# A change to a kernel

A Trainium2 kernel in raw Bass for eight cores. Each change is traced through the code before it is run; then its result is given, and at the end why.

## The inputs

From the reference program:

~~~python
kernel_name = 'mk_adaln_d1_jaxref_1024_29e85e'
def setup_inputs(seed: int = 0):
    np.random.seed(seed)
    _w = jnp.asarray
    def _L0_attn_setup():
        import jax, jax.numpy as jnp
        import numpy as np
        B, S, D_IN, D_H = (8, 2048, 1024, 1024)
        LR = 0.01
        key = jax.random.key(seed)
        ks = jax.random.split(key, 6)
        return {'in_seq': jax.random.normal(ks[0], (B, S, D_IN), jnp.float32), 'theta_K': jax.random.normal(ks[1], (D_H, D_IN), jnp.float32) * 0.02, 'theta_V': jax.random.normal(ks[2], (D_H, D_IN), jnp.float32) * 0.02, 'theta_Q': jax.random.normal(ks[3], (D_H, D_IN), jnp.float32) * 0.02, 'W0': jax.random.normal(ks[4], (D_H, D_H), jnp.float32) * 0.02, 'b0': jnp.zeros((D_H,), jnp.float32)}
    _L0_attn_in = _L0_attn_setup()
    def _L0_ffn_setup():
        import jax, jax.numpy as jnp
        import numpy as np
        TOP_K = 2
        key = jax.random.key(seed)
        ks = jax.random.split(key, 8)
        B, S, H, F, E = (1, 1024, 1024, 1024, 8)
        Fs = 2 * F
        s = lambda k, shape, scale: jax.random.normal(k, shape, dtype=jnp.float32) * scale
        return {'x': s(ks[0], (B, S, H), 1.0), 'router_w': s(ks[1], (H, E), 0.02), 'gate_w': s(ks[2], (E, H, F), 0.02), 'up_w': s(ks[3], (E, H, F), 0.02), 'down_w': s(ks[4], (E, F, H), 0.02), 'shared_gate_w': s(ks[5], (H, Fs), 0.02), 'shared_up_w': s(ks[6], (H, Fs), 0.02), 'shared_down_w': s(ks[7], (Fs, H), 0.02)}
    _L0_ffn_in = _L0_ffn_setup()
    _L0_c = _w((lambda *s: np.random.randn(*s).astype(np.float32) * 0.05)(4, 1024))
    _L0_wmod = _w((lambda *s: np.random.randn(*s).astype(np.float32) * 0.05)(1024, 6 * 1024) * (1024 ** -0.5))
    _d = {
        "L0_attn_in_seq": _L0_attn_in["in_seq"],
        "L0_attn_theta_K": _L0_attn_in["theta_K"],
        "L0_attn_theta_V": _L0_attn_in["theta_V"],
        "L0_attn_theta_Q": _L0_attn_in["theta_Q"],
        "L0_attn_W0": _L0_attn_in["W0"],
        "L0_attn_b0": _L0_attn_in["b0"],
        "L0_ffn_router_w": _L0_ffn_in["router_w"],
        "L0_ffn_gate_w": _L0_ffn_in["gate_w"],
        "L0_ffn_up_w": _L0_ffn_in["up_w"],
        "L0_ffn_down_w": _L0_ffn_in["down_w"],
        "L0_ffn_shared_gate_w": _L0_ffn_in["shared_gate_w"],
        "L0_ffn_shared_up_w": _L0_ffn_in["shared_up_w"],
        "L0_ffn_shared_down_w": _L0_ffn_in["shared_down_w"],
        "L0_c": _L0_c,
        "L0_wmod": _L0_wmod,
    }
    _x0 = _d["L0_attn_in_seq"]
    _d["L0_attn_in_seq"] = jax.random.normal(jax.random.fold_in(jax.random.key(seed), 1), (4, 4096, 1024), dtype=_x0.dtype)
    del _x0
    return _d
~~~

## The kernel

This version passes the check below. Parts that the changes do not touch are left out, as marked.

~~~python
import numpy as np
import ml_dtypes
from contextlib import ExitStack
import concourse.bass as bass
import concourse.mybir as mybir
from concourse.bass_utils import run_bass_kernel_spmd
F32 = mybir.dt.float32
BF16 = mybir.dt.bfloat16
U32 = mybir.dt.uint32
AF = mybir.ActivationFunctionType
ALU = mybir.AluOpType
AX = mybir.AxisListType
P = 128
D = 1024
DT = 8
LR = 0.01
EPS = 1e-5
STEP = 2 * LR / D
# ... lines 19 to 26 left out
def ap(t, offset, dims):
    return bass.AP(t, offset, dims)
class Chain:
    def __init__(self, eng, sem):
        self.eng, self.sem, self.n = eng, sem, 0
    def then(self, ins):
        ins.then_inc(self.sem, 1)
        self.n += 1
    def wait(self):
        self.eng.wait_ge(self.sem, self.n)
# ... lines 37 to 42 left out
def build_schedule(NPRE, NG):
    NS, NBK = NG // 2, (NG + 3) // 4
# ... lines 45 to 51 left out
    def norm_of(g):
        return [("ln", g), ("xn", g), ("x", g)]
    def update(s, dt):
        return [("u", s, dt), ("wa", s, dt), ("wc", s, dt)]
    out += [("gr", 0), ("kt", 0, 0), ("n", 0, 0), ("gr", 1), ("n", 0, 1), ("kt", 0, 1), ("n", 0, 2), ("vrow",)]
    if own(0):
        out += [("n", 0, 3), ("kt", 1, 0), ("n", 0, 4), ("kt", 1, 1), ("v", 0, 0, 0), ("n", 0, 5), ("v", 0, 0, 1)]
        out += [("n", 0, 6), ("v", 0, 0, 2), ("n", 1, 0), ("v", 0, 0, 3), ("n", 1, 1), ("qcol",)]
# ... lines 60 to 80 stand in the diff
        grad, fill = [[] for _ in range(2)], [[] for _ in range(DT)]
        def norm(g, i):
            (grad[1] if i < 2 else fill[i - 2]).append(("ln", g))
            fill[i - 1].append(("xn", g))
            fill[i].append(("x", g))
# ... lines 86 to 122 left out
        for i in range(8):
            if not own(0) and 1 <= s < 5 and i == 6:
                fill[i] += [("zero", s - 1)]
            if own(0) and s == 6:
                fill[i] += [("r5", i)]
            if own(0) and s == 7 and i < 4:
                fill[i] += [("r5", 8 + 2 * i), ("r5", 9 + 2 * i)]
        if own(0) and s == 7:
            fill[6] += [("bc", 5, 0)]
            fill[7] += [("bc", 5, 1)]
        if NPRE and s == 3:
            fill[5] += [("qcol",)]
# ... lines 135 to 157 stand in the diff
        elif own(s):
            if first:
                out += [("qg", s)]
            out += [("kw1", s, 0), ("g", s, 0), ("kw1", s, 1), ("sc", s), ("qw", s, 0), ("o", s, 0)] + grad[0]
            out += [("g", s, 1), ("qw", s, 1), ("o", s, 1)] + grad[1]
        else:
            out += [("kw1", s, 0), ("g", s, 0), ("kw1", s, 1), ("sc", s)]
            out += [("v", s + 1, 0, 0)] + grad[0] + [("g", s, 1), ("v", s + 1, 0, 1)] + grad[1]
        if last:
            break
        for dt in range(DT):
# ... lines 169 to 179 left out
            out += fill[dt]
# ... lines 181 to 184 left out
        out += [("kw", s + 1, et) for et in range(DT - 2, DT)]
    g = NG - 2
    out += [("l2a", g + 1), ("l2b", g), ("gu", 0), ("er", NS - 2), ("gu", 1), ("l2c", g), ("l2b", g + 1), ("gu", 2),
# ... lines 188 to 195 stand in the diff
        if step[2] < DT - 1:
            return []
        return ["p_rhs", "p_rhs", "e_rhs0", "e_rhs1"]
    if kind == "n":
        return ["p_n", "v_nB"] + (["a_nT"] if step[2] < 6 else [])
    return {
        "ln": ["v_var", "a_rstd"], "xn": ["v_xn"], "x": ["p_x", "a_x"], "k": ["p_k", "a_k"], "q": ["p_q", "a_q"],
        "gr": ["p_gr", "v_gr"], "qg": ["p_qg", "v_qg"],
        "kt": ["p_kt", "a_kt"], "sc": ["p_rhs", "p_rhs", "e_rhs0", "e_rhs1"], "g": ["p_g", "p_g", "e_G0", "e_G1"],
# ... lines 205 to 211 left out
def count_signals(sched):
    total, at = {}, {}
    for step in sched:
# ... lines 215 to 221 left out
def place_banks(SCHED, AT):
    bank, before, held = {}, {}, [[], []]
    n = 0
    for step in SCHED:
        kind = step[0]
        if kind in FREED_BY:
# ... lines 228 to 248 left out
        self.total, self.at = count_signals(self.sched)
        self.bank, self.before = place_banks(self.sched, self.at)
ROLES = (Role(0, SPLIT // P, 640), Role(SPLIT // P, (SEQ - SPLIT) // P, 512))
def build_program():
# ... lines 253 to 256 left out
    d_wmod = nc.dram_tensor("wmod", [D, 6 * D], F32, kind="ExternalInput")
# ... lines 258 to 269 left out
    d_zero = nc.dram_tensor("zero", [P, D], BF16, kind="ExternalInput")
# ... lines 271 to 281 left out
    with ExitStack() as octx:
        E = octx.enter_context
        def sem(name):
            return E(nc.semaphore(name))
        S = {name: sem(name) for name in sorted(set(ROLES[0].total) | set(ROLES[1].total))}
        ld_role = sem("ld_role")
        ld_const, ld_vb = sem("ld_const"), sem("ld_vb")
        ld_wm = [sem(f"ld_wm{i}") for i in range(MODS)]
        ld_row = [sem(f"ld_row{i}") for i in range(4)]
        ld_thV, ld_Qrw = (sem(n) for n in ("ld_thV", "ld_Qrw"))
        ld_w0, ld_thK = ([sem(f"ld_{n}{i}") for i in range(2)] for n in ("w0", "thK"))
        ld_x, ld_xp = [sem("ld_x0"), sem("ld_x1")], [sem(f"ld_xp{i}") for i in range(1, 4)]
        ld_xe = [sem("ld_xe0"), sem("ld_xe1")]
        st_x2, st_h2 = [sem("st_x2_0"), sem("st_x2_1")], [sem("st_h2_0"), sem("st_h2_1")]
        st_gb = sem("st_gb")
        ld_h2T = [sem(f"ld_h2T{i}") for i in range(3)]
        st_hx = [sem(f"st_hx{i}") for i in range(3)]
        ld_g = [sem("ld_g0"), sem("ld_g1")]
        ld_u = [sem("ld_u0"), sem("ld_u1")]
        ld_d = [sem("ld_d0"), sem("ld_d1")]
        ld_hx = sem("ld_hx")
        ld_x2 = [sem(f"ld_x2_{i}") for i in range(RING)]
        st_ring = [sem(f"st_ring{i}") for i in range(RING)]
        ld_yg = [sem(f"ld_yg{i}") for i in range(6)]
        ld_z = [sem(f"ld_z{i}") for i in range((OWN_MAX + 3) // 4)]
        st_out = sem("st_out")
        p_xT, p_g2, p_u2, p_y = (sem("p_" + n) for n in ("xT", "gate", "up", "y"))
        a_own, a_c, a_init, a_W0, a_xT, a_g2 = (sem("a_" + n) for n in ("own", "c", "init", "W0", "xT", "gate"))
# ... lines 310 to 316 stand in the diff
            return E(nc.sbuf_tensor(name, shape, dt))
        s_ident = T("s_ident", [P, P], BF16)
        s_role = T("s_role", [1, 1], U32)
# ... lines 320 to 337 left out
        with ExitStack() as xctx:
            xb = xctx.enter_context(nc.sbuf_tensor("xb", [P, D], F32))
        h2x = T("h2x", [P, 2 * D], BF16)
        with ExitStack() as actx:
            def TA(name, shape, dt):
                return actx.enter_context(nc.sbuf_tensor(name, shape, dt))
            thK = TA("s_thK", [P, DT * D], BF16)
            thQ = TA("s_thQ", [P, DT * D], BF16)
            hft, Kft, rowstg = [None, None], [None, None], [None, None]
            for y in range(2):
                with ExitStack() as rctx:
                    rowstg[y] = rctx.enter_context(nc.sbuf_tensor(f"rowstg{y}", [P, 2 * 2 * D], F32))
# ... lines 350 to 367 left out
            tmpo = TA("tmpo", [P, D], F32)
# ... lines 369 to 372 left out
            ga_bc = TA("ga_bc", [P, D], F32)
            cb_bc = TA("cb_bc", [P, D], F32)
            sb_bc = TA("sb_bc", [P, D], F32)
# ... lines 376 to 388 left out
            with ExitStack() as rctx:
                rowstg2 = rctx.enter_context(nc.sbuf_tensor("rowstg2", [P, 2 * D], F32))
# ... lines 391 to 398 left out
            xn = TA("xn", [P, D], BF16)
            silc = TA("silc", [P, DT], F32)
# ... lines 401 to 405 left out
        with ExitStack() as bctx:
            def TB(name, shape, dt):
                return bctx.enter_context(nc.sbuf_tensor(name, shape, dt))
            w0g = TB("w0g", [P, DT * D], BF16)
# ... lines 410 to 425 left out
        with ExitStack() as zctx:
            zb0 = zctx.enter_context(nc.sbuf_tensor("zb0", [P, 8 * D], F32))
            zctx.enter_context(nc.sbuf_tensor("under_z", [P, 4 * DT * D], BF16))
            zb1 = zctx.enter_context(nc.sbuf_tensor("zb1", [P, 4 * D], F32))
        def x_rows(g):
# ... lines 431 to 442 stand in the diff
            NS, NBK, NSEG = NG // 2, (NG + 3) // 4, NE * REG
            SCHED, TOTAL, AT, BANK, BEFORE = r.sched, r.total, r.at, r.bank, r.before
            h2hi, w1g = pair[NBK % 2], pair[1 - NBK % 2]
            wG, wU, wD = (w0g, w1g), (w0u, w1u), (w0d, w1d)
            def own(s):
                return 2 * s >= NPRE
            def after(eng, name, *step):
                eng.wait_ge(S[name], AT[name, step])
# ... lines 451 to 511 left out
            def last_block(i, jh):
                return ap(rowstg[0], 2 * D * i + 128 + jh * D, [[4 * D, P], [256, 4], [1, 128]])
            def row_sums(row):
                return {2: ga_bc, 3: sb_bc, 4: cb_bc, 5: tmpo}[row]
            def row_half(row, jh):
                if row == 5 and not NPRE:
                    return last_block(1, jh)
# ... lines 519 to 529 stand in the diff
                for step in SCHED:
                    kind, arg = step[0], step[1:]
                    if step in (("kw", 0, DT - 1), ("es", NPRE // 2)):
                        {"kw": lambda: t.wait_ge(ld_vb, 64), "es": lambda: t.wait_ge(a_init, 2)}[kind]()
                    if kind == "x":
                        b = At[BANK[step, 0]]
                        after(t, "v_xn", "xn", arg[0])
# ... lines 537 to 540 left out
                    elif kind == "colc":
                        b = A[BANK[step, 0]]
                        t.wait_ge(v_mod, DT)
# ... lines 544 to 547 left out
                        m.then_inc(S["p_col"], 1)
                    elif kind == "cols":
                        b = A[BANK[step, 0]]
                        t.wait_ge(v_mod, 2 * DT)
# ... lines 552 to 555 left out
                        m.then_inc(S["p_col"], 1)
# ... lines 557 to 580 left out
                        m.then_inc(S["p_qc"], 1)
                    elif kind == "bc":
                        row, jh = arg
# ... lines 584 to 593 stand in the diff
                    elif kind == "k0":
                        for dt in range(DT):
                            t.wait_ge(S["v_thK"], dt + 1)
                            if dt == 0:
                                after(t, "a_x", "x", 3)
                            for et in K0_ENDS:
                                m = t.matmul(K0[et][:, 0:512], thK[:, dt * D + et * P:dt * D + (et + 1) * P],
                                             hft[0][:, dt * 512:(dt + 1) * 512], start=(dt == 0), stop=(dt == DT - 1))
                                if dt == DT - 1:
                                    m.then_inc(S["p_k"], 1)
# ... lines 604 to 821 left out
            def gate_up(t, k, fj):
                kind, i, u = BLK[k][0], BLK[k][1], UNIT[k]
                n = DT * k + fj
                if fj == 0:
                    if FIRST[u] == k:
                        t.wait_ge(ld_g[u % 2], 16 * (u // 2 + 1))
# ... lines 828 to 925 left out
            def scalar_prog(s_, own_, flag_reg):
                for step in SCHED:
                    kind, arg = step[0], step[1:]
                    if kind == "ln":
                        after(s_, "v_var", "ln", arg[0])
                        own_.then(s_.activation(lnt[:, 14:15], lnt[:, 13:14], AF.Ln, bias=EPS))
                        own_.wait()
                        s_.activation(lnt[:, 15:16], lnt[:, 14:15], AF.Exp, scale=-0.5).then_inc(S["a_rstd"], 1)
# ... lines 934 to 945 stand in the diff
                    elif kind == "zero":
                        i = arg[0]
                        s_.dma_start(ap(d_hx, 2 * i * CAP * D, [[ZR * D, CAP // ZR], [CAP * D, 2], [1, ZR * D]]),
                                     ap(d_zero, 0, [[0, CAP // ZR], [0, 2], [1, ZR * D]])).then_inc(ld_const, 16)
                    elif kind == "vrow":
                        for jh in range(2):
# ... lines 952 to 963 stand in the diff
                            s_.wait_ge(ld_w0[dt // 4], 16)
                        s_.copy(Wbf[:, dt * D:(dt + 1) * D], WT[:, dt * D:(dt + 1) * D]).then_inc(a_W0, 1)
                    elif kind == "k" or kind == "q":
# ... lines 967 to 974 stand in the diff
                        o = et * 512 + lo
                        if step == ("k", 0, 6):
                            s_.wait_ge(S["v_kc"], 1)
                        s_.activation(dst[:, o:o + n], A[BANK[step, 0]][:, 0:n], AF.Identity,
                                      bias=bias[:, et:et + 1]).then_inc(S["a_" + kind], 1)
                    elif kind == "k0e":
                        for et in K0_ENDS[0::2]:
                            s_.activation(Kft[0][:, et * 512:(et + 1) * 512], K0[et][:, 0:512], AF.Identity,
# ... lines 983 to 997 left out
                    elif kind == "g":
                        s, cc = arg
                        for jh in range(2 if own(s) else 1):
                            s_.wait_ge(S["p_g"], AT["p_g", step] - 1 + jh)
                            o = cc * D + jh * 512
                            s_.activation(Gsb[:, o:o + 512], U[jh][:, 0:512], AF.Identity,
                                          scale=-STEP).then_inc(S[f"e_G{jh}"], 1)
# ... lines 1005 to 1011 left out
                    elif kind == "l2a":
# ... lines 1013 to 1015 left out
                        own_.wait()
                        s_.activation(l[:, 15:16], l[:, 14:15], AF.Exp, scale=-0.5).then_inc(S["a_rstd2"], 1)
# ... lines 1018 to 1085 left out
            def vector_prog(v, own_, flag_reg):
                def moments(x, l, done):
                    v.bn_stats(l[:, 0:6], x[:, 0:512])
                    own_.then(v.bn_stats(l[:, 6:12], x[:, 512:1024]))
                    own_.wait()
                    v.bn_aggr(l[:, 12:14], l[:, 0:12]).then_inc(done, 1)
                for step in SCHED:
                    kind, arg = step[0], step[1:]
                    if kind == "ln":
# ... lines 1095 to 1100 stand in the diff
                        moments(t_[:, o:o + D], lnt, S["v_var"])
                    elif kind == "xn":
                        g = arg[0]
# ... lines 1104 to 1106 left out
                        t_, o = x_place(g, NPRE)
                        v.tensor_scalar(xn[:, :], t_[:, o:o + D], lnt[:, 12:13], lnt[:, 15:16],
                                        op0=ALU.subtract, op1=ALU.mult).then_inc(S["v_xn"], 1)
                    elif kind == "mc" or kind == "ms":
                        dt, a_ = arg[0], cb_bc if kind == "mc" else sb_bc
                        n = dt if kind == "mc" else DT + dt
                        if n == 0:
                            v.wait_ge(a_c, 1)
                        v.wait_ge(ld_wm[n % MODS], 16 * (n // MODS + 1))
                        w = wmb[:, (n % MODS) * D:(n % MODS + 1) * D]
                        if dt == 0:
                            v.tensor_scalar_mul(a_[:, :], w, silc[:, 0:1]).then_inc(v_mod, 1)
                        else:
# ... lines 1120 to 1133 stand in the diff
                        v.wait_ge(ld_row[jh], 16 * (7 + dt))
                        stage, acc = last_block(0, jh), last_block(1, jh)
# ... lines 1136 to 1142 stand in the diff
                        row, dt = arg
                        n, acc = MOD_ROWS.index(arg), row_sums(row)
                        v.wait_ge(ld_row[n % 2], 16 * (n // 2 + 1))
                        w = x2b[:, (n % 2) * D:(n % 2 + 1) * D]
                        if dt == 0:
                            v.tensor_scalar_mul(acc[:, :], w, silc[:, 0:1]).then_inc(v_mod, 1)
                        else:
                            v.wait_ge(v_mod, 2 * DT + MOD_ROWS.index((row, dt - 1)) + 1)
                            v.scalar_tensor_tensor(acc[:, :], w, silc[:, dt:dt + 1], acc[:, :],
                                                   op0=ALU.mult, op1=ALU.add).then_inc(v_mod, 1)
                    elif kind == "colc":
# ... lines 1154 to 1158 left out
                        own_.wait()
# ... lines 1160 to 1170 left out
                    elif kind == "k0e":
                        v.wait_ge(S["v_kc"], 1)
                        for et in K0_ENDS[1::2]:
                            v.wait_ge(S["p_k"], K0_ENDS.index(et) + 1)
# ... lines 1175 to 1190 left out
                    elif kind == "bc":
# ... lines 1192 to 1200 left out
                        if not NPRE and row == 2 and jh == 1:
                            after(v, "v_bc", *step)
                            own_.then(v.tensor_scalar(tmpo[:, :], dst[:, :], 0.0, 0.5, op0=ALU.is_ge, op1=ALU.subtract))
                            own_.wait()
                            own_.then(v.scalar_tensor_tensor(dst[:, :], dst[:, :], 4.0, tmpo[:, :],
                                                             op0=ALU.mult, op1=ALU.mult))
                            own_.wait()
                            v.scalar_tensor_tensor(dst[:, :], dst[:, :], 0.5, tmpo[:, :],
                                                   op0=ALU.max, op1=ALU.mult).then_inc(bounded, 1)
                    elif kind == "gr":
# ... lines 1211 to 1222 left out
                        own_.wait()
# ... lines 1224 to 1274 left out
                    elif kind == "o":
# ... lines 1276 to 1294 left out
                        v.tensor_add(x2, x2, tmpo[:, :]).then_inc(S["v_x2"], 1)
# ... lines 1296 to 1311 left out
                    elif kind == "l2c":
# ... lines 1313 to 1318 left out
                        own_.wait()
                        v.scalar_tensor_tensor(h2m[:, (c16 % 3) * D:(c16 % 3 + 1) * D], tmpo[:, :],
                                               lnt2[:, g % 2 * 16 + 15:g % 2 * 16 + 16], sb_bc[:, :], op0=ALU.mult, op1=ALU.add).then_inc(S["v_h2"], 1)
                    elif kind == "er":
# ... lines 1323 to 1326 left out
                        own_.wait()
# ... lines 1328 to 1331 left out
                        own_.wait()
# ... lines 1333 to 1341 left out
                        own_.wait()
# ... lines 1343 to 1345 left out
                        own_.wait()
# ... lines 1347 to 1351 left out
                        own_.wait()
                        own_.then(v.reciprocal(rcol[:, 4:6], rcol[:, 2:4]))
                        own_.wait()
                        w0 = 2 * (2 * s - NPRE)
# ... lines 1356 to 1358 left out
                    elif kind == "es":
# ... lines 1360 to 1364 left out
                        own_.wait()
# ... lines 1366 to 1368 left out
                        own_.wait()
                        own_.then(v.tensor_tensor(ov3, ov3, ap(s_slot, NE, [[3 * NE, P], [0, 2], [1, NE]]), op=ALU.mult))
                        own_.wait()
                        own_.then(v.tensor_add(slotab[:, :], slotab[:, :], over[:, :]))
                        own_.wait()
# ... lines 1374 to 1376 left out
                        own_.wait()
                        own_.then(v.reduce_sum(slf[:, :], ap(mk4, 0, [[4 * NE, P], [NE, 4], [1, NE]]), axis=AX.X))
                        own_.wait()
                        w0 = 2 * (2 * s - NPRE)
                        v.tensor_copy(sl2[:, w0:w0 + 4], slf[:, :]).then_inc(S["v_slot"], 1)
# ... lines 1382 to 1385 left out
                own_.wait()
                own_.then(v.reduce_max(flagf[:, NE:NE + 1], flagf[:, 0:NE], axis=AX.X))
                own_.wait()
# ... lines 1389 to 1401 left out
            def vector_moe(v, own_, flag_reg):
# ... lines 1403 to 1437 left out
                def add_routed(c16):
                    z, o = zslot(c16)
                    v.wait_ge(ld_z[c16 // 4], 16)
                    for k2 in range(2):
                        landed, n, rows = y_place(c16, k2)
                        v.wait_ge(landed, 16 * n)
                        if k2 or c16 < 4:
                            own_.wait()
# ... lines 1446 to 1487 left out
            def gpsimd_prog(g, own_, flag_reg):
                def first_state():
                    for i in range(2):
                        g.dma_start(WT[:, 4 * i * D:4 * (i + 1) * D],
                                    ap(d_w0T, 4 * i * P * D, [[D, P], [P * D, 4], [1, D]])).then_inc(ld_w0[i], 16)
# ... lines 1493 to 1495 left out
                g.wait_ge(v_mod, 2)
# ... lines 1497 to 1499 left out
                g.wait_ge(v_mod, DT + 3)
                w_cast(g, thV, d_thV, ld_thV)
                if NPRE:
                    first_state()
                    g.wait_ge(ld_thV, 16)
                    g.wait_ge(ld_w0[1], 16)
# ... lines 1506 to 1510 left out
                if NPRE:
                    for i, (row, q) in enumerate(((2, ga_bc), (5, tmpo))):
# ... lines 1513 to 1517 left out
                        own_.then(g.tensor_scalar_min(t1, q[:, :], -0.25))
                        own_.wait()
                        g.tensor_sub(t0, t0, t1)
                        own_.then(g.tensor_single_scalar(q[:, :], q[:, :], 0.0, op=ALU.is_ge))
                        own_.wait()
                        own_.then(g.tensor_mul(q[:, :], q[:, :], t0))
                        own_.wait()
# ... lines 1525 to 1530 stand in the diff
                    for jh in range(2):
                        q = last_block(0, jh)
                        g.tensor_scalar_max(t0, q, 0.25)
                        own_.then(g.tensor_scalar_min(t1, q, -0.25))
                        own_.wait()
                        g.tensor_sub(t0, t0, t1)
                        own_.then(g.tensor_single_scalar(q, q, 0.0, op=ALU.is_ge))
                        own_.wait()
                        own_.then(g.tensor_mul(q, q, t0))
                        own_.wait()
                        own_.then(g.tensor_add(q, q, t1))
                        own_.wait()
                    g.dma_start(ap(d_gb, 0, [[D, P], [128, DT], [1, 128]]),
                                ap(rowstg[0], 128, [[4 * D, P], [256, DT], [1, 128]])).then_inc(st_gb, 16)
                def w_matrix(u, dst, which, done):
                    if u in (0, NE + 1):
                        half = 0 if u == 0 else 1
                        t, row, first = ((d_sgw, 2 * D, half * D), (d_suw, 2 * D, half * D),
                                         (d_sdw, D, half * D * D))[which]
                    else:
                        t, row, first = (d_gw, d_uw, d_dw)[which], D, (u - 1) * D * D
# ... lines 1552 to 1572 stand in the diff
                        after(g, "p_rhs", *step)
                        w_matrix(0, w0d, 2, ld_d[0])
                    if step[0] != "es":
# ... lines 1576 to 1607 left out
                def gather_rows(rows):
                    for i in range(RING):
                        g.wait_ge(st_ring[i], 16 * ring_uses(i))
                    for n, c16 in enumerate(Z_ORDER):
                        for k2 in range(2):
                            if n >= NY // 2:
                                g.wait_ge(v_z, n - NY // 2 + 1)
                            landed, _, place = y_place(c16, k2)
# ... lines 1616 to 1618 left out
                            ).then_inc(landed, 16)
                g.wait_ge(p_y, Y0[S1])
                with g.If_ne(flag_reg, 0):
                    beyond()
                    gather_rows(NSEG)
                with g.If_eq(flag_reg, 0):
# ... lines 1625 to 1645 stand in the diff
                    if n >= 2:
                        sy.wait_ge(v_mod, 2 * DT + n - 1)
                    row, dt = MOD_ROWS[n]
                    sy.dma_start(x2b[:, (n % 2) * D:(n % 2 + 1) * D],
# ... lines 1650 to 1678 stand in the diff
                            load_last(0)
                            load_last(1)
                        if arg[0] + 2 < 2 * DT:
                            load_last(arg[0] + 2)
                    elif kind == "mr":
                        if MOD_ROWS.index(arg) + 2 < len(MOD_ROWS):
                            load_mod_row(MOD_ROWS.index(arg) + 2)
# ... lines 1686 to 1689 left out
                    elif kind == "xe":
                        if NPRE:
                            sy.wait_ge(bounded, 2)
                        else:
                            sy.wait_ge(v_mod, 2 * DT + 6)
                        for g in (NPRE, NPRE + 1):
                            sy.dma_start(x2b[:, (g % 2) * D:(g % 2 + 1) * D], x_rows(g)).then_inc(ld_xe[g % 2], 16)
# ... lines 1697 to 1701 left out
                    elif kind == "l2c" and arg[0] + 2 < NG:
# ... lines 1703 to 1705 left out
                        sy.dma_start(x2b[:, (g % 2) * D:(g % 2 + 1) * D], x_rows(g)).then_inc(ld_xe[g % 2], 16)
# ... lines 1707 to 1808 left out
        def scalar_prog(s_):
            flag_reg = s_.alloc_register("beyond_act")
            s_.dma_start(s_ident[:, :], d_ident[:, :]).then_inc(ld_const, 16)
            s_.dma_start(xb[:, :], x_rows(0)).then_inc(ld_x[0], 16)
            s_.dma_start(b_f32[:, :], ap(d_b0, 0, [[512, 2], [1, 512]])).then_inc(ld_vb, 16)
            for g in range(1, 4):
                t_, o = x_place(g)
                s_.dma_start(t_[:, o:o + D], x_rows(g)).then_inc(ld_xp[g - 1], 16)
# ... lines 1817 to 1821 left out
            s_.activation(silc[:, :], silc[:, :], AF.Silu).then_inc(a_c, 1)
# ... lines 1823 to 1845 left out
        def load_mod(sy, n):
            if n >= MODS:
                sy.wait_ge(v_mod, n - MODS + 1)
# ... lines 1849 to 1852 left out
            sy.dma_start(wmb[:, o:o + D],
                         ap(d_wmod, (n % DT) * P * 6 * D + row * D, [[6 * D, P], [1, D]])).then_inc(ld_wm[n % MODS], 16)
# ... lines 1855 to 1926 left out
~~~

## The check

Each version is built for the chip and then run in the instruction-level simulator with its race detector on. The run must end, and the outputs must be finite and agree with the reference within bounds. A version can fail by a data race, a semaphore race, a deadlock, NaN or inf, wrong values, a read of memory that it has not written, or a refusal by the build. The simulator fills memory that was never written with NaN and refuses most reads of bytes that still belong to an earlier tile.

## Change 1, to the kernel above

~~~diff
--- before.py
+++ after.py
@@ -60,21 +60,23 @@
         out += [("qs", dt) for dt in range(DT)] + [("n", 1, 2)]
         for et in range(DT):
             out += ([("n", 1, et + 3)] if et < 4 else []) + [("q", 0, et)]
-        out += [("v", 0, 1, i) for i in range(4)] + [("qg", 0), ("qg", 1)]
+            if 2 <= et < 6:
+                out += norm_of(et + 2)
+            elif et >= 6:
+                out += [("row", et - 6)]
+        out += [("v", 0, 1, i) for i in range(4)] + [("row", 2), ("row", 3), ("qg", 0), ("qg", 1)]
     else:
         out += [("n", 0, 3), ("v", 0, 0, 0), ("n", 0, 4), ("v", 0, 0, 1), ("n", 0, 5), ("v", 0, 0, 2), ("n", 0, 6)]
         out += [("v", 0, 0, 3)] + [("v", 0, 1, i) for i in range(4)]
     out += [("w0", dt) for dt in range(DT)] + [("kw", 0, et) for et in range(DT)]
     if own(0):
-        out += [("kw1", 0, 0), ("g", 0, 0), ("kw1", 0, 1), ("row", 0), ("row", 1), ("sc", 0), ("row", 2), ("qw", 0, 0)]
-        out += [("g", 0, 1), ("row", 3), ("qw", 0, 1)] + update(0, 0) + [("row", 4)] + update(0, 1) + [("row", 5), ("xe",)]
-        out += update(0, 2) + [("row", 6), ("b", 0)] + update(0, 3) + [("row", 7), ("bc", 2, 0), ("bc", 2, 1), ("o", 0, 0)]
-        out += update(0, 4) + [("row", 8), ("o", 0, 1)] + update(0, 5) + [("row", 9), ("row", 10)]
-        out += update(0, 6) + [("row", 11)] + update(0, 7) + norm_of(4) + [("row", 12)]
-        out += [("v", 1, 0, 0), ("kw", 1, 0), ("kw", 1, 1)] + norm_of(5) + [("row", 13), ("v", 1, 0, 1), ("kw", 1, 2)]
-        out += [("kw", 1, 3), ("row", 14)] + norm_of(6) + [("v", 1, 0, 2), ("kw", 1, 4), ("row", 15), ("v", 1, 0, 3)]
-        out += norm_of(7) + [("kw", 1, 5), ("row", 16)] + [("v", 1, 1, i) for i in range(4)] + [("row", 17)]
-        out += [("kw", 1, 6), ("kw", 1, 7), ("row", 18)] + [("zero", i) for i in range(4)]
+        out += [("kw1", 0, 0), ("g", 0, 0), ("kw1", 0, 1), ("row", 4), ("row", 5), ("xe",), ("sc", 0), ("qw", 0, 0)]
+        out += [("row", 6), ("row", 7), ("g", 0, 1), ("qw", 0, 1), ("bc", 2, 0), ("bc", 2, 1)] + update(0, 0) + [("o", 0, 0)]
+        out += update(0, 1) + [("row", 16), ("v", 1, 0, 0), ("o", 0, 1)] + update(0, 2) + [("row", 17), ("v", 1, 0, 1)]
+        out += [("kw", 1, 0), ("b", 0)] + update(0, 3) + [("zero", 0), ("row", 18), ("v", 1, 0, 2), ("kw", 1, 1)]
+        out += update(0, 4) + [("row", 19), ("v", 1, 0, 3), ("kw", 1, 2)] + update(0, 5) + [("row", 20), ("v", 1, 1, 0)]
+        out += [("kw", 1, 3)] + update(0, 6) + [("row", 21), ("v", 1, 1, 1), ("kw", 1, 4)] + update(0, 7) + [("zero", 1)]
+        out += [("row", 22), ("v", 1, 1, 2), ("kw", 1, 5), ("v", 1, 1, 3), ("row", 23), ("kw", 1, 6), ("kw", 1, 7)]
     for s in range(1 if own(0) else 0, NS):
         j, first = s // 2, s % 2 == 0
         last = s == NS - 1
@@ -135,23 +137,20 @@
         if NPRE and s in (4, 5):
             for i in range(4):
                 fill[(1, 2, 5, 7)[i] if first else (1, 2, 4, 7)[i]] += [("qs", 4 * (s - 4) + i)]
-        if NPRE and s in (2, 4, 6):
-            row = {2: 4, 4: 3, 6: 2}[s]
+        if NPRE and s in (0, 2, 4, 6):
+            row = {0: 4, 2: 3, 4: 2, 6: 5}[s]
             for dt in range(DT):
                 (grad[1] if dt < 2 else fill[dt - 1]).append(("mr", row, dt))
-        if NPRE and s in (3, 5, 7):
-            for i in range(3 if s < 7 else 2):
-                fill[(2, 4, 6)[i]] += [("mr", 5, 3 * (s // 2 - 1) + i)]
-        for row, at, dt in ((4, 3, 3), (3, 5, 3), (2, 7, 5), (5, 8, 0)):
+        for row, at, dt in ((4, 2, 5), (3, 4, 5), (2, 6, 5), (5, 8, 0)):
             if NPRE and s == at:
                 fill[dt] += [("bc", row, 0)]
                 fill[dt + 1] += [("bc", row, 1)]
         if NPRE and s == NPRE // 2 - 1:
             fill[6] += [("xe",)]
         if own(s) and s == 1:
-            out += [("kw1", 1, 0), ("g", 1, 0), ("row", 19), ("kw1", 1, 1), ("sc", 1), ("row", 20), ("qw", 1, 0)]
-            out += [("row", 21)] + [("k", 1, et) for et in range(4)] + [("row", 22)] + [("k", 1, et) for et in range(4, DT)]
-            out += [("row", 23), ("g", 1, 1), ("qw", 1, 1)] + [("bc", row, jh) for row in (4, 3) for jh in range(2)]
+            out += [("kw1", 1, 0), ("g", 1, 0), ("kw1", 1, 1), ("sc", 1), ("qw", 1, 0)] + [("k", 1, et) for et in range(4)]
+            out += [("zero", 2)] + [("k", 1, et) for et in range(4, DT)] + [("zero", 3), ("g", 1, 1), ("qw", 1, 1)]
+            out += [("bc", row, jh) for row in (3, 4) for jh in range(2)]
             for g in range(2):
                 out += [("l2a", g), ("l2b", g), ("l2c", g)]
             out += [("o", 1, 0)] + grad[0] + [("o", 1, 1)] + grad[1]
@@ -188,8 +187,7 @@
             ("es", NS - 2), ("ht", g), ("gu", 3), ("l2c", g + 1), ("gu", 4), ("ht", g + 1), ("gu", 5), ("er", NS - 1),
             ("gu", 6), ("es", NS - 1), ("gu", 7)]
     return out
-MOD_ROWS = ([(4, dt) for dt in range(DT)] + [(5, dt) for dt in range(3)] + [(3, dt) for dt in range(DT)] +
-            [(5, dt) for dt in range(3, 6)] + [(2, dt) for dt in range(DT)] + [(5, dt) for dt in range(6, DT)])
+MOD_ROWS = [(row, dt) for row in (4, 3, 2, 5) for dt in range(DT)]
 def signals(step):
     kind = step[0]
     if kind == "kw":
@@ -310,7 +308,7 @@
         v_own, v_mod, v_flag, v_act, v_y, v_x3, v_z, v_out = (sem("v_" + n) for n in (
             "own", "mod", "flag", "act", "y", "x3", "z", "out"))
         g_set, g_own, g_row, bounded = sem("g_set"), sem("g_own"), sem("g_row"), sem("bounded")
-        a_row = sem("a_row")
+        ld_sum = sem("ld_sum")
         (o_w, o_hx, o_g, o_sg, o_u, o_act, o_y, o_ye, o_st) = (sem("o_" + n) for n in (
             "w", "hx", "g", "sg", "u", "act", "y", "ye", "st"))
         def T(name, shape, dt):
@@ -431,12 +429,16 @@
             return ap(d_x, g * P * D, [[D, P], [1, D]])
         def x_slot(g, NPRE):
             return 1 if NPRE and g % 2 and 4 <= g < NPRE + 6 else 0
+        def beside(g, NPRE):
+            return not NPRE and 5 <= g < 8
         def x_place(g, NPRE=0):
             if 1 <= g < 4:
                 return ((x2b, 0), (x2b, D), (tmpo, 0))[g - 1]
+            if beside(g, NPRE):
+                return ((cb_bc, 0), (sb_bc, 0), (tmpo, 0))[g - 5]
             return ((xb, 0), (rowstg2, D))[x_slot(g, NPRE)]
         def x_count(g, NPRE):
-            return sum(x_slot(i, NPRE) == x_slot(g, NPRE) for i in (0, *range(4, g + 1)) if i <= g)
+            return sum(x_slot(i, NPRE) == x_slot(g, NPRE) for i in (0, *range(4, g + 1)) if i <= g and not beside(i, NPRE))
         def programs(r):
             NPRE, NCH, CAP = r.npre, r.nch, r.cap
             NG, REG, OVB, HC, TEW = NPRE + NCH, NCH * P, NE * CAP, CAP // 2, CAP // P
@@ -519,11 +521,9 @@
                 return row_sums(row)[:, jh * 512:(jh + 1) * 512]
             def row_stage(n):
                 t, i = (x2b, rowstg2)[n % 4 // 2], n % 2
-                if 8 <= n < 12:
-                    t, i = rowstg[1], n - 8
-                elif 12 <= n < 18:
-                    t, i = ((rowstg2, 0), (rowstg2, 1), (rowstg[1], 3))[n % 3]
-                elif n >= 18:
+                if n >= 16:
+                    t, i = rowstg[1], 2 + n % 2
+                elif n >= 8:
                     t = rowstg2
                 return t[:, i * D:(i + 1) * D]
             def tensor_prog(t, flag_reg):
@@ -584,10 +584,10 @@
                         b = A[BANK[step, 0]]
                         if NPRE:
                             t.wait_ge(v_mod, 2 * DT + MOD_ROWS.index((row, DT - 1)) + 1)
-                        elif row in (2, 5):
-                            t.wait_ge(v_mod, 3 * DT if row == 2 else 5 * DT)
+                        elif row == 4:
+                            t.wait_ge(g_row, DT)
                         else:
-                            t.wait_ge(g_row, DT if row == 4 else 2 * DT)
+                            t.wait_ge(v_mod, {2: 3, 3: 4, 5: 6}[row] * DT)
                         free_bank(t, step)
                         t.matmul(b[:, 0:512], ones_f[:, :], row_half(row, jh),
                                  start=True, stop=True).then_inc(S["p_bc"], 1)
@@ -934,12 +934,8 @@
                     elif kind == "x":
                         g = arg[0]
                         after(s_, "p_x", "x", g)
-                        if g == 4 and not NPRE:
-                            s_.wait_ge(g_row, 2)
                         s_.copy(ap(hft[(g // 4) % 2], (g % 4) * P, [[DT * 512, P], [512, DT], [1, P]]),
                                 ap(At[BANK[step, 0]], 0, [[1024, P], [P, DT], [1, P]])).then_inc(S["a_x"], 1)
-                        if 4 <= g < 8 and not NPRE:
-                            s_.dma_start(xb[:, :], x_rows(g + 1)).then_inc(ld_x[0], 16)
                     elif kind == "cols":
                         s_.wait_ge(ld_const, 16 * 5)
                         s_.copy(absoffs[0:1, :], s_ebase[0:1, :]).then_inc(a_init, 1)
@@ -952,12 +948,6 @@
                             s_.wait_ge(S["p_vr"], jh + 1)
                             s_.activation(h2m[0:1, jh * 512:(jh + 1) * 512], A[BANK[step, jh]][0:1, 0:512],
                                           AF.Identity, scale=-1.0).then_inc(S["a_vr"], 1)
-                    elif kind == "row" and arg[0] >= DT:
-                        n = arg[0]
-                        dt, acc = n % DT, (cb_bc, sb_bc)[n // DT - 1]
-                        s_.wait_ge(ld_row[n % 4], 16 * (n // 4 + 1))
-                        s_.activation(acc[:, :] if dt == 0 else row_stage(n), row_stage(n), AF.Identity,
-                                      scale=silc[:, dt:dt + 1]).then_inc(a_row, 1)
                     elif kind == "w0":
                         dt = arg[0]
                         if dt % 4 == 0:
@@ -967,8 +957,8 @@
                         j, et = arg
                         dst, bias = (Kft[j % 2], kb) if kind == "k" else (Qft, qb)
                         lo, n = block_cols(j, kind)
-                        if kind == "k" and j == 1 and not NPRE and et % 4 == 0:
-                            s_.wait_ge(g_row, 10 if et else 3)
+                        if kind == "k" and (j, et) == (1, 0) and not NPRE:
+                            s_.wait_ge(v_mod, 4 * DT)
                         if kind == "q" and (j, et) == (NPRE // 4, 0):
                             s_.wait_ge(S["v_qc"], 1)
                         after(s_, "p_" + kind, *step)
@@ -1095,6 +1085,8 @@
                         g = arg[0]
                         if 1 <= g < 4:
                             v.wait_ge(ld_xp[g - 1], 16)
+                        elif beside(g, NPRE):
+                            v.wait_ge(ld_xp[g - 5], 32)
                         else:
                             v.wait_ge(ld_x[x_slot(g, NPRE)], 16 * x_count(g, NPRE))
                         t_, o = x_place(g, NPRE)
@@ -1120,14 +1112,15 @@
                             v.wait_ge(v_mod, n)
                             v.scalar_tensor_tensor(a_[:, :], w, silc[:, dt:dt + 1], a_[:, :],
                                                    op0=ALU.mult, op1=ALU.add).then_inc(v_mod, 1)
-                    elif kind == "row" and arg[0] < DT:
-                        dt = arg[0]
-                        v.wait_ge(ld_row[dt % 4], 16 * (dt // 4 + 1))
+                    elif kind == "row":
+                        n, dt = arg[0], arg[0] % DT
+                        acc = sb_bc if n >= 16 else ga_bc
+                        v.wait_ge(*((ld_row[n % 2], 16 * (n // 2 - 5)) if n >= 16 else (ld_row[n % 4], 16 * (n // 4 + 1))))
                         if dt == 0:
-                            v.tensor_scalar_mul(ga_bc[:, :], row_stage(dt), silc[:, 0:1]).then_inc(v_mod, 1)
+                            v.tensor_scalar_mul(acc[:, :], row_stage(n), silc[:, 0:1]).then_inc(v_mod, 1)
                         else:
-                            v.wait_ge(v_mod, 2 * DT + dt)
-                            v.scalar_tensor_tensor(ga_bc[:, :], row_stage(dt), silc[:, dt:dt + 1], ga_bc[:, :],
+                            v.wait_ge(v_mod, (3 * DT if n >= 16 else 2 * DT) + dt)
+                            v.scalar_tensor_tensor(acc[:, :], row_stage(n), silc[:, dt:dt + 1], acc[:, :],
                                                    op0=ALU.mult, op1=ALU.add).then_inc(v_mod, 1)
                     elif kind == "r5":
                         i, (dt, jh) = arg[0], divmod(arg[0], 2)
@@ -1136,7 +1129,7 @@
                         if dt == 0:
                             v.tensor_scalar_mul(acc, stage, silc[:, 0:1]).then_inc(v_mod, 1)
                         else:
-                            v.wait_ge(v_mod, 3 * DT + i - 1)
+                            v.wait_ge(v_mod, 4 * DT + i - 1)
                             v.scalar_tensor_tensor(acc, stage, silc[:, dt:dt + 1], acc,
                                                    op0=ALU.mult, op1=ALU.add).then_inc(v_mod, 1)
                     elif kind == "mr":
@@ -1525,6 +1518,26 @@
                         g.tensor_add(q[:, :], q[:, :], t1).then_inc(bounded, 1)
                     g.wait_ge(bounded, 2)
                     g.dma_start(d_gb[:, :], row_sums(5)[:, :]).then_inc(st_gb, 16)
+                def load_sum(n):
+                    g.dma_start(row_stage(n), ap(d_wmod, (n - DT) * P * 6 * D + 4 * D, [[6 * D, P], [1, D]])).then_inc(ld_sum, 16)
+                if not NPRE:
+                    g.wait_ge(a_c, 1)
+                    g.wait_ge(v_mod, 3 * DT)
+                    after(g, "v_xn", "xn", 5)
+                    load_sum(DT)
+                    for n in range(DT, 2 * DT):
+                        w, dt = row_stage(n), n - DT
+                        g.wait_ge(ld_sum, 16 * (dt + 1))
+                        if dt:
+                            g.wait_ge(g_row, dt)
+                        if n + 1 < 2 * DT:
+                            load_sum(n + 1)
+                        if dt == 0:
+                            g.tensor_scalar_mul(cb_bc[:, :], w, silc[:, 0:1]).then_inc(g_row, 1)
+                        else:
+                            own_.then(g.tensor_scalar_mul(w, w, silc[:, dt:dt + 1]))
+                            own_.wait()
+                            g.tensor_add(cb_bc[:, :], cb_bc[:, :], w).then_inc(g_row, 1)
                 def bound_last():
                     after(g, "v_bc", "bc", 5, 1)
                     t0, t1 = last_block(1, 0), last_block(1, 1)
@@ -1552,21 +1565,12 @@
                     g.dma_start(ap(dst, 0, [[DT * D, P], [D, DT], [1, D]]),
                                 ap(t, first, [[row, P], [P * row, DT], [1, D]])).then_inc(done, 16)
                 for step in SCHED:
-                    if step[0] == "row" and step[1] >= DT:
-                        n = step[1]
-                        acc = (cb_bc, sb_bc)[n // DT - 1]
-                        g.wait_ge(a_row, n - DT + 1)
-                        if n > DT:
-                            g.wait_ge(g_row, n - DT)
-                        if n % DT:
-                            g.tensor_add(acc[:, :], acc[:, :], row_stage(n)).then_inc(g_row, 1)
-                        else:
-                            g.sem_inc(g_row, 1)
                     if not NPRE and step == ("bc", 5, 1):
                         bound_last()
+                    if step == ("k", NBK - 1, DT - 1):
+                        after(g, "p_k", *step)
+                        w_matrix(0, w0g, 0, ld_g[0])
                     if step == ("q", NBK - 1, DT - 1):
-                        after(g, "p_k", "k", NBK - 1, DT - 1)
-                        w_matrix(0, w0g, 0, ld_g[0])
                         after(g, "p_q", *step)
                         w_matrix(0, w0u, 1, ld_u[0])
                     if step == ("sc", NS - 1):
@@ -1625,21 +1629,21 @@
                     gather_rows(OVB)
             def sync_prog(sy, flag_reg):
                 def load_row(n):
-                    if n >= 14:
-                        sy.wait_ge(g_row, n - (9 if n >= 20 else 10))
-                    elif n >= 12:
-                        sy.wait_ge(v_mod, 3 * DT)
-                        sy.wait_ge(g_row, n - 11)
-                    elif n >= 4:
+                    if n >= 18:
+                        sy.wait_ge(v_mod, 3 * DT + n - 17)
+                    elif n >= 16:
+                        sy.wait_ge(v_mod, 2 * DT + n - 11)
+                    elif 4 <= n < 8:
                         sy.wait_ge(v_mod, 2 * DT + n - 3)
                     elif n == 0:
                         sy.wait_ge(ld_vb, 64)
+                    landed = ld_row[n % 2] if n >= 16 else ld_row[n % 4]
                     sy.dma_start(row_stage(n), ap(d_wmod, (n % DT) * P * 6 * D + (2, 4, 3)[n // DT] * D,
-                                                  [[6 * D, P], [1, D]])).then_inc(ld_row[n % 4], 16)
+                                                  [[6 * D, P], [1, D]])).then_inc(landed, 16)
                 def load_last(i):
                     dt, jh = divmod(i, 2)
                     if i >= 2:
-                        sy.wait_ge(v_mod, 3 * DT + i - 1)
+                        sy.wait_ge(v_mod, 4 * DT + i - 1)
                     sy.dma_start(last_block(0, jh), ap(d_wmod, dt * P * 6 * D + 5 * D + jh * 512,
                                                        [[6 * D, P], [128, 4], [1, 128]])).then_inc(ld_row[jh], 16)
                 def load_mod_row(n):
@@ -1650,29 +1654,38 @@
                                  ap(d_wmod, dt * P * 6 * D + row * D, [[6 * D, P], [1, D]])).then_inc(ld_row[n % 2], 16)
                 for step in SCHED:
                     kind, arg = step[0], step[1:]
-                    if NPRE and step == ("u", 1, 4):
+                    if NPRE and step == ("w0", 0):
+                        sy.wait_ge(ld_w0[1], 16)
                         load_mod_row(0)
                         load_mod_row(1)
                     if (kind == "xn" and arg[0] > 3) or kind == "vrow":
                         last = arg[0] if arg else 3
                         after(sy, "v_xn", "xn", last)
                         for g in range(4, NG):
-                            before = [i for i in range(4, g) if x_slot(i, NPRE) == x_slot(g, NPRE)]
-                            if last == (before[-1] if before else 3) and (NPRE or not 5 <= g < 9):
-                                t_, o = x_place(g, NPRE)
+                            before = [i for i in range(4, g) if x_slot(i, NPRE) == x_slot(g, NPRE) and not beside(i, NPRE)]
+                            t_, o = x_place(g, NPRE)
+                            if beside(g, NPRE):
+                                if last == 3:
+                                    sy.wait_ge(S["p_col"], 2)
+                                    sy.dma_start(t_[:, o:o + D], x_rows(g)).then_inc(ld_xp[g - 5], 16)
+                            elif last == (before[-1] if before else 3):
                                 sy.dma_start(t_[:, o:o + D], x_rows(g)).then_inc(ld_x[x_slot(g, NPRE)], 16)
                     elif kind == "mc":
                         load_mod(sy, arg[0] + MODS)
                     elif kind == "ms" and DT + arg[0] + MODS < 2 * DT:
                         load_mod(sy, DT + arg[0] + MODS)
-                    elif kind == "w0" and arg[0] == 0:
-                        if not NPRE:
-                            sy.wait_ge(ld_w0[0], 16)
-                            for n in range(4):
-                                load_row(n)
+                    elif step == ("qcol",) and not NPRE:
+                        sy.wait_ge(ld_w0[0], 16)
+                        for n in range(4):
+                            load_row(n)
                     elif kind == "row":
-                        if arg[0] + 4 < 3 * DT:
-                            load_row(arg[0] + 4)
+                        n = arg[0]
+                        if n < 4:
+                            load_row(n + 4)
+                        elif n < 6:
+                            load_row(n + 12)
+                        elif 16 <= n < 22:
+                            load_row(n + 2)
                     elif kind == "r5":
                         if arg[0] == 0:
                             after(sy, "p_o", "o", 6, 0)
~~~

### Trace

1. The hunks in order.
   - Schedule, role 0 (`NPRE == 0`): norms 4 to 7 and rows 0 and 1 move into the q loop. Rows 8 to 15 leave the schedule. v/kw of s=1 and "zero" move among the updates.
   - Schedule, pre role: "mr" and "bc" move to other s values. In s=1, rows 19 to 23 go, and bc order becomes 3, 4.
   - `MOD_ROWS` is reordered, `a_row` goes and `ld_sum` comes.
   - `beside`/`x_place`/`x_count`: tiles 5 to 7 go in `cb_bc`, `sb_bc`, `tmpo`.
   - `row_stage`: 8..15 use `rowstg2`, 16+ use `rowstg[1]` slots 2 and 3.
   - Tensor bc waits are renumbered.
   - Scalar: the g_row wait, the x DMA and the row step go; k(1,0) waits `v_mod`.
   - Vector: ln of beside tiles, row 16..23 into `sb_bc`, r5 renumbered.
   - GpSimd: row 4 summed in `cb_bc`, step loop trimmed, `w0g` issued at k.
   - Sync: load_row, load_last, tile loads and trigger steps.

2. Counts of `v_mod`, role 0. mc and ms give 16, rows 0..7 give 17..24, rows 16..23 give 25..32, r5 gives 33..48. Row 16 (dt 0) multiplies; row 17 waits `3 * DT + dt` = 25; row 23 waits 31. r5 i=2 waits 4·8+1 = 33, the increment of i=0, the same half; i=15 waits 46, that of i=13. Tensor bc waits {2: 24, 3: 32, 5: 48}. The counts agree.

3. Is a wait on `ld_row` met by another load? Rows 0 and 4 take `ld_row[0]` to 32, then row 16 waits 16·(8−5) = 48, row 18 waits 64, row 22 waits 96. `ld_row[1]` runs alike with rows 1, 5, 17..23. The r5 wait is 16·(7+0) = 112, the seventh load. Row 16's load waits `2 * DT + 16 - 11` = 21, which is row 4 done; row 18's waits 25, row 16 done; row 23's waits 30, row 21 done. At most one load is in flight per semaphore, which meets the Trainium skill's DMA warning about two in-flight DMAs sharing one semaphore. The first two r5 loads come after o(6,0), beyond row 23.

4. Staging memory. Rows 0 to 3 go in x2b and rowstg2 at `qcol` instead of w0. Does an ordering vanish? The printed gates are the same (`ld_vb`, `ld_w0[0]`, and `v_xn` of tile 3 passed at vrow, which precedes qcol), so x2b tiles 1 and 2 are consumed. Rows 4..7 wait 17..20, each the earlier occupant. Rows 16+ use `rowstg[1]` slots 2 and 3. The old code guarded slots 0 and 1 at x 4 (g_row 2) and slots 2 and 3 at k, so those alias hft[1] and Kft[1]. No row now uses slots 0 and 1, so the dropped g_row wait at x 4 has nothing to protect. k(1,0) waits `4 * DT` = 32, row 23 done. Closed.

5. Tiles 5 to 7. At vrow sync waits `v_xn` of xn 3, loads tile 4 into xb, then waits `p_col` 2 and loads `cb_bc`, `sb_bc`, `tmpo`. Could cb_bc or sb_bc still be read? Their last readers before these loads are colc and cols, each incrementing p_col after its matmul. Could p_col block sync? cols needs `v_mod` 16, hence sync's mod loads at mc/ms; no printed step after vrow is mc, ms or cols, and the head of the schedule is left out. Whether "gr" touches tmpo is also in left-out lines.

6. Tile counting: `x_count(4)` is tiles 0, 4 = 2, a wait of 32. Tile 8 has before = [4], so it loads after xn 4, and x_count is 3, a wait of 48. Tile 9 follows xn 8. With NPRE, `beside` is false and everything reduces to the old form.

7. bc 2 on vector writes tmpo after xn 7, behind its own `v_bc` wait. Row 16 writes `sb_bc` after xn 6: xn 7 lies between, and further v_mod waits. GpSimd writes `cb_bc` only after `after(g, "v_xn", "xn", 5)`.

8. GpSimd loop. It waits a_c, v_mod 24 and xn 5, then loads row 8 in rowstg2 slot 0; rows 2, 3, 6, 7 are done at 24. dt=0: ld_sum 16, load row 9 into slot 1, multiply, g_row 1. dt=1: ld_sum 32, g_row 1, load row 10 into slot 0, last read by dt 0. dt=7: ld_sum 128, g_row 7, no load, g_row 8. The multiply in place is followed by `own_.wait()` before the add, as the Trainium skill demands between dependent Pool instructions on SBUF where cores may differ. All operands are SBUF. Tensor bc 4 waits g_row 8.

9. Does blocking GpSimd until row 7 deadlock? Row 7 on vector needs sync's loads and schedule steps before g(0,1); the printed GpSimd steps lie far later (k of the last block, sc, es). `first_state` sits before this block. No cycle appears.

10. Sync's xe waits 22, row 5 done, before x2b is overwritten. Row steps 0..3 load 4..7, 4 and 5 load 16 and 17, and 16..21 load 18..23: every scheduled row has a load, in time.

11. Pre role. Loads 0 and 1 go to x2b at w0 after vrow. mr row 4 runs in s=0, 3 in s=2, 2 in s=4, 5 in s=6. bc 4 is at s=2, after mr. bc 2 jh 1 falls in fill[6] of s=6. xe waits `bounded` 2 before refilling x2b, which hints that the bound scratch may be there; would it meet mr 5 rows? mr (5,7) enters fill[6] first, since that loop precedes the bc loop, so v_bc of bc(2,1) follows all row reads on vector. bc 5 at s=8 follows too.

12. v and kw of s=1 inside the updates: kw(1,0) comes after update 2, and kw(1,5) after update 7, so each et lags its own dt. v(1,0,0) is first. tensor's `ld_vb` wait at kw(0,7) suggests the bias enters late, after b. v(1,0,0) now precedes o(0,1); place_banks is recomputed from the schedule, its body left out. `w0g` at k has the same p_k wait it had. "zero" still totals four.

13. Forecast: no printed line breaks. The riskiest new access is the tile loads over `cb_bc`, `sb_bc`, `tmpo`, closed by `sy.wait_ge(S["p_col"], 2)` with v_xn of tile 3. The remaining doubt is in left-out users of tmpo and the bank placement, where a data race would be the likeliest failure.

Verdict before the run: it passes the check (chance of passing: 77 in 100).

### Result

The version passed the check. It also gave the right result on a Trainium2 chip.

## Why change 1 passed

A near version failed with a semaphore race:

~~~text
SemaphoreRace: DVE (I-32930) waits for semaphore $171 ld_row2 >= 32, which can be met by SP (I-46385) (incremented it to 32) and also by SP (I-46388) (incremented it to 48): on hardware the wait may pass after either.
~~~

From that version to this one:

~~~diff
--- before.py
+++ after.py
@@ -1116,5 +1116,5 @@
                         n, dt = arg[0], arg[0] % DT
                         acc = sb_bc if n >= 16 else ga_bc
-                        v.wait_ge(*((ld_row[2 + n % 2], 16 * (n // 2 - 5)) if n >= 16 else (ld_row[n % 4], 16 * (n // 4 + 1))))
+                        v.wait_ge(*((ld_row[n % 2], 16 * (n // 2 - 5)) if n >= 16 else (ld_row[n % 4], 16 * (n // 4 + 1))))
                         if dt == 0:
                             v.tensor_scalar_mul(acc[:, :], row_stage(n), silc[:, 0:1]).then_inc(v_mod, 1)
@@ -1125,5 +1125,5 @@
                     elif kind == "r5":
                         i, (dt, jh) = arg[0], divmod(arg[0], 2)
-                        v.wait_ge(ld_row[jh], 16 * (3 + dt))
+                        v.wait_ge(ld_row[jh], 16 * (7 + dt))
                         stage, acc = last_block(0, jh), last_block(1, jh)
                         if dt == 0:
@@ -1632,9 +1632,11 @@
                     if n >= 18:
                         sy.wait_ge(v_mod, 3 * DT + n - 17)
+                    elif n >= 16:
+                        sy.wait_ge(v_mod, 2 * DT + n - 11)
                     elif 4 <= n < 8:
                         sy.wait_ge(v_mod, 2 * DT + n - 3)
                     elif n == 0:
                         sy.wait_ge(ld_vb, 64)
-                    landed = ld_row[2 + n % 2] if n >= 16 else ld_row[n % 4]
+                    landed = ld_row[n % 2] if n >= 16 else ld_row[n % 4]
                     sy.dma_start(row_stage(n), ap(d_wmod, (n % DT) * P * 6 * D + (2, 4, 3)[n // DT] * D,
                                                   [[6 * D, P], [1, D]])).then_inc(landed, 16)
~~~

The place most easily broken is the reuse of `ld_row` by rows 16 to 23. In the near version row 16's load signalled `ld_row[2 + n % 2]`, which is `ld_row[2]`, and had no `v_mod` gate, because the branch `elif 4 <= n < 8` skips it. Sync issues it at step row 4, while row 6's load on the same semaphore may still be in flight.

The message fits: the Vector wait `ld_row2 >= 32` is row 6's (16·(6//4+1) = 32), and the increments to 32 and 48 are the second and third loads on that semaphore, those of rows 6 and 16; row 2's made it 16. The rule is the message's own, and the Trainium skill's DMA page agrees: two DMAs in flight on one semaphore can fill each other's count.

The passing version moves the signal to `ld_row[n % 2]` and adds `sy.wait_ge(v_mod, 2 * DT + n - 11)`. Row 16 waits 21, reached when row 4 is summed, so row 4's wait for 32 on `ld_row[0]` has already passed; row 17 waits 22, after row 5. Rows 18 and up wait `3 * DT + n - 17`, the sum of the row two before. The r5 wait becomes `16 * (7 + dt)`, since each of the two semaphores now carries six row loads first.

The trace in hindsight. The forecast was right. Step 3 decided it: it counted 32, 48, 64, 96 and 112 and found each reused semaphore gated by `v_mod` 21, 25 and 30; recounted, these hold. Step 4's "Rows 4..7 wait 17..20, each the earlier occupant" holds too: `n % 4 // 2` sends row 4 to x2b slot 0, row 0's place. Step 1 misfiles one hunk, with no effect on the forecast: the `own(s) and s == 1` block, which loses rows 19 to 23 and swaps the bc order, belongs to role 0 and not to the pre role, since the other row steps stand under `own(0)`; "zero" 2 and 3 move into that block and not among the updates.

Steps 5 and 12 rested on left-out lines (the head of the schedule, "gr", `place_banks`), and step 4 inferred the aliasing of `rowstg[1]`. The pass settles, for the simulator, the doubts on `tmpo` users and bank placement; the chip run gave the right result.

To carry over. When loads are moved onto an already used DMA semaphore, and an earlier count on it is waited for before the total, check for each new load that a wait on the consumer's progress, or on the completion of the earlier loads, stands before its issue, so that every such earlier count on that semaphore has been met, and recount all later thresholds.
